# A change to a kernel

A Trainium2 kernel in raw Bass. Each change is traced through the code before it is run; then its result is given, and at the end why.

## The inputs

From the reference program:

~~~python
kernel_name = 'mk_seq_postln_d1_jaxref_r4_80e6c5'
~~~

The reference program's inputs, by name, type and shape:

~~~text
L0_attn_x: float32 [2, 2048, 256]
L0_attn_Wqkv: float32 [768, 256]
L0_attn_bqkv: float32 [768]
L0_attn_Wproj: float32 [256, 256]
L0_attn_bproj: float32 [256]
L0_attn_scale: float32 []
L0_ffn_w_fc: float32 [1024, 256]
L0_ffn_b_fc: float32 [1024]
L0_ffn_w_proj: float32 [256, 1024]
L0_ffn_b_proj: float32 [256]
~~~

## The kernel

This version passes the check below. Parts that the changes do not touch are left out, as marked.

~~~python
from contextlib import ExitStack
import concourse.bass as bass
from concourse import mybir
F32 = mybir.dt.float32
BF16 = mybir.dt.bfloat16
F16 = mybir.dt.float16
U32 = mybir.dt.uint32
U16 = mybir.dt.uint16
ALU = mybir.AluOpType
ACT = mybir.ActivationFunctionType
AX_X = mybir.AxisListType.X
P = 128
HEADS = 16
LN_EPS = 1e-5
DEN_EPS = 1e-3
BLOCK_K = 32
MANTISSA = 3
EXPONENT_BITS = 0x7F80
F16_STEP = 2.0 ** -24
PRODUCT_STEP = (2.0 ** -MANTISSA / F16_STEP) ** 2
BIAS = 127
TO_GRID = (2 * BIAS + MANTISSA - 24) << 7
def wait(engine, sem, value):
    if isinstance(value, int) and value <= 0:
        return
    engine.wait_ge(sem, value)
def block_kernel(nc, x, Wqkv, bqkv, Wproj, bproj, scale, w_fc, b_fc, w_pr, b_pr, out):
    BATCH, T, C = x.shape
    HID = w_fc.shape[0]
    CC = C // P
    TILES = 4
    TOK = TILES * P
    ROUNDS = T // TOK
    CHUNKS = BATCH * ROUNDS
    E = 3 * C // P
    HC = HID // P
    HALF = HID // 2
    HD = C // HEADS
    HPC = P // HD
    XB = C // BLOCK_K
    HB = HID // BLOCK_K
    NB = (HID + 2 * C) // P
    WARM_UP = 20
# ... lines 44 to 46 left out
    with ExitStack() as ctx:
        def sb(name, shape, dt=F32):
            return ctx.enter_context(nc.sbuf_tensor(name, shape, dt))
        def bank(name):
            return ctx.enter_context(nc.psum_tensor(name, [P, 512], F32))
        def sem(name):
            return ctx.enter_context(nc.semaphore(name))
# ... lines 54 to 62 left out
        w_fcT = sb("w_fcT", [P, CC, HID], BF16)
        w_prT = sb("w_prT", [P, HC, C], BF16)
        w_amax = sb("w_amax", [P, 2, HC * XB])
        w_inv = sb("w_inv", [P, 2, HC * XB], BF16)
        w_pow = sb("w_pow", [P, 2, HC * XB, 2], BF16)
        bqkv_sb = sb("bqkv_sb", [P, E])
        zbias = sb("zbias", [P, 4])
# ... lines 70 to 98 left out
        x1 = sb("x1", [P, 2, TILES, C])
        x_amax = sb("x_amax", [P, TILES * XB])
        x_inv = sb("x_inv", [P, TILES * XB], BF16)
        x_pow = sb("x_pow", [P, TILES * XB, 2], BF16)
        x_round = sb("x_round", [P, TILES * C], F16)
        xq = sb("xq", [P, TILES, C], BF16)
        xqT = sb("xqT", [P, CC, TOK], BF16)
        h = sb("h", [P, TILES, HID])
        h_amax = sb("h_amax", [P, TILES, HB])
        h_inv = sb("h_inv", [P, TILES, HB], BF16)
        h_pow = sb("h_pow", [P, TILES, HB, 2], BF16)
        h_round = sb("h_round", [P, 2, HID], F16)
        hq = sb("hq", [P, TILES, HID], BF16)
        hT = sb("hT", [P, 2, HC, P], BF16)
        r2 = sb("r2", [P, TILES, C])
        w_fc_sb = h[:, 0:2].rearrange("p t n -> p (t n)").rearrange("p (e c) -> p e c", c=C)
# ... lines 115 to 141 left out
        s_wT = sem("weightsT_ready")
        s_w_amax, s_w_exp, s_w_inv, s_w_round, s_wq = sem("w_amax_done"), sem("w_exponent_done"), sem("w_grid_ready"), sem("w_rounded"), sem("w_quantised")
        s_w_pow = sem("w_power_ready")
        s_w16_ps, s_w16 = sem("wq_transposed"), sem("wqT_ready")
# ... lines 146 to 156 left out
        s_kvsum = sem("kv_summed")
        s_qk = sem("qk_ready")
        s_num = sem("num_ready")
        s_den_ps = sem("den_in_psum")
        s_den = sem("den_clipped")
        s_rec = sem("rec_ready")
        s_recw = sem("rec_wide_ready")
        s_recb = sem("rec_broadcast")
        s_y = sem("y_ready")
        s_proj = sem("proj_in_psum")
        s_r1 = sem("residual1_ready")
        s_st1 = sem("stats1_ready")
        s_mv1 = sem("mean_var1_ready")
        s_ve1 = sem("vareps1_ready")
        s_rs1 = sem("rstd1_ready")
        s_sh1 = sem("shift1_ready")
        s_x1 = sem("x1_ready")
        s_xamax, s_xexp, s_xinv = sem("x_amax_done"), sem("x_exponent_done"), sem("x_grid_ready")
        s_xround = sem("x_rounded")
        s_xq = sem("xq_ready")
        s_xqT_ps, s_xqT = sem("xqT_in_psum"), sem("xqT_ready")
        s_h_ps = sem("h_in_psum")
        s_h = sem("h_ready")
        s_hamax, s_hexp, s_hinv = sem("h_amax_done"), sem("h_exponent_done"), sem("h_grid_ready")
        s_hround = sem("h_rounded")
        s_hq = sem("hq_ready")
        s_hT_ps, s_hT = sem("hT_in_psum"), sem("hT_ready")
        s_down = sem("down_in_psum")
        s_r2 = sem("residual2_ready")
        s_st2 = sem("stats2_ready")
        s_mv2 = sem("mean_var2_ready")
        s_ve2 = sem("vareps2_ready")
        s_rs2 = sem("rstd2_ready")
        s_sh2 = sem("shift2_ready")
        s_o = sem("out_ready")
        s_o_last = sem("last_out_ready")
        block = ctx.enter_context(nc.Block())
        def run(engine, step):
            with engine.Fori(0, ROUNDS - 1) as i:
                step((2 * i + 2, 0), (2 * i + 1, 1), (2 * i, 0))
                step((2 * i + 3, 1), (2 * i + 2, 0), (2 * i + 1, 1))
        @block.sync
        def _(sp):
            Wqkv_d = Wqkv.rearrange("(e p) c -> p e c", p=P)
            sp.dma_start(x_sb[:, 0], x_d[0, 0]).then_inc(s_x[0], 16)
            sp.dma_start(Wqkv_sb[:, 0:4], Wqkv_d[:, 0:4]).then_inc(s_wqk, 16)
            sp.dma_start(Wqkv_sb[:, 4:6], Wqkv_d[:, 4:6]).then_inc(s_wv, 16)
            sp.dma_start(w_fc_sb, w_fc.rearrange("(e p) c -> p e c", p=P)).then_inc(s_wfc, 16)
            sp.dma_start(w_pr_sb, w_pr.rearrange("(e p) c -> p e c", p=P)).then_inc(s_wpr, 16)
            sp.dma_start(x_sb[:, 1], x_d[1, 0]).then_inc(s_x[1], 16)
            def load(S, b, R):
                wait(sp, s_r1, 2 * S - 2)
                sp.dma_start(x_sb[:, b], x_d[b, bass.ds(R, 1)].rearrange("o p t c -> (o p) t c")).then_inc(s_x[b], 16)
            def store(S, b, R):
                wait(sp, s_o, S + 1)
                sp.dma_start(out_d[b, bass.ds(R, 1)].rearrange("o p t c -> (o p) t c"), o_sb[:, :, :]).then_inc(s_out, 16)
                wait(sp, s_out, 16 * S + 16)
                sp.sem_inc(s_ofree, 1)
            sp.wait_ge(s_bsplit, 5)
            sp.wait_ge(s_rows0, 1)
            for r in range(3):
                sp.dma_start(bias_rows[r:r + 1, 0:HID], b_part[:, r, 0:HC]).then_inc(s_brow, 16)
                sp.dma_start(bias_rows[r:r + 1, HID:HID + C], b_part[:, r, HC:HC + CC]).then_inc(s_brow, 16)
                sp.dma_start(bias_rows[r:r + 1, HID + C:], b_part[:, r, HC + CC:]).then_inc(s_brow, 16)
            sp.sem_inc(s_ofree, 1)
            load(2, 0, 1)
            with sp.Fori(0, ROUNDS - 2) as i:
                load(2 * i + 3, 1, i + 1)
                store(2 * i, 0, i)
                load(2 * i + 4, 0, i + 2)
                store(2 * i + 1, 1, i)
            load(CHUNKS - 1, 1, ROUNDS - 1)
            for n in range(CHUNKS - 4, CHUNKS - 1):
                store(n, n % 2, n // 2)
            for t in range(TILES):
                sp.wait_ge(s_o_last, t + 1)
                sp.dma_start(out_d[1, ROUNDS - 1, :, t], o_sb[:, t]).then_inc(s_out, 16)
            sp.wait_ge(s_out, 16 * (CHUNKS - 1 + TILES))
        @block.gpsimd
        def _(pool):
            nc.gpsimd.memset(ident[:, :], 0.0).then_inc(s_id, 1)
            pool.wait_ge(s_id, 1)
            nc.gpsimd.affine_select(out=ident[:, :], in_=ident[:, :], compare_op=ALU.not_equal, fill=1.0, base=0,
                                    pattern=[[-1, P]], channel_multiplier=1).then_inc(s_id, 1)
            nc.gpsimd.memset(minus_half[:, :], -0.5).then_inc(s_half, 1)
            pool.wait_ge(s_half, 1)
            def q_times_ksum(n, b, c):
                wait(pool, s_f[0], 2 * n + c + 1)
                wait(pool, s_ksum, 2 * n + c + 1)
                nc.gpsimd.tensor_tensor(qk[:, c], qf[:, c], ksum[:, b, c], ALU.mult).then_inc(s_qk, 1)
            def q_times_kvsum(n, b, c):
                wait(pool, s_kvsum, 2 * n + c + 1)
                nc.gpsimd.tensor_tensor(num[:, c], qf[:, c], kvsum[:, b, c], ALU.mult).then_inc(s_num, 1)
            def scale_shift(S, vareps, rstd, negmean, shift, s_ve, s_rs, s_sh):
                wait(pool, s_ve, S + 1)
                nc.gpsimd.tensor_tensor(rstd[:, :], vareps[:, :], minus_half[:, :], ALU.pow).then_inc(s_rs, 1)
                wait(pool, s_rs, S + 1)
                nc.gpsimd.tensor_tensor(shift[:, :], negmean[:, :], rstd[:, :], ALU.mult).then_inc(s_sh, 1)
            def round_x(S, b):
                wait(pool, s_xinv, S + 1)
                nc.gpsimd.tensor_tensor(x_round[:, :].rearrange("p (g j) -> p g j", j=BLOCK_K),
                                        x1[:, b].rearrange("p t (g j) -> p (t g) j", j=BLOCK_K),
                                        x_inv[:, :].unsqueeze(2).broadcast_to([P, TILES * XB, BLOCK_K]),
                                        ALU.mult).then_inc(s_xround, 1)
            def round_h(S, t):
                wait(pool, s_hinv, 4 * S + t + 1)
                if t >= 2:
                    wait(pool, s_hq, 4 * S + t - 1)
                nc.gpsimd.tensor_tensor(h_round[:, t % 2].rearrange("p (g j) -> p g j", j=BLOCK_K),
                                        h[:, t].rearrange("p (g j) -> p g j", j=BLOCK_K),
                                        h_inv[:, t].unsqueeze(2).broadcast_to([P, HB, BLOCK_K]),
                                        ALU.mult).then_inc(s_hround, 1)
            def round_w(n):
                w = (w_fc_sb, w_pr_sb)[n].rearrange("p e (g j) -> p (e g) j", j=BLOCK_K)
                wait(pool, s_w_inv, n + 1)
                if n == 1:
                    pool.wait_ge(s_wq, 1)
                nc.gpsimd.tensor_tensor(w_round.rearrange("p (g j) -> p g j", j=BLOCK_K), w,
                                        w_inv[:, n].unsqueeze(2).broadcast_to([P, HC * XB, BLOCK_K]),
                                        ALU.mult).then_inc(s_w_round, 1)
            def scale_shift_1(n):
                scale_shift(n, vareps1, rstd1, negmean1, shift1, s_ve1, s_rs1, s_sh1)
            def scale_shift_2(n):
                scale_shift(n, vareps2, rstd2, negmean2, shift2, s_ve2, s_rs2, s_sh2)
            round_w(0)
            q_times_ksum(0, 0, 0)
            q_times_ksum(0, 0, 1)
            q_times_kvsum(0, 0, 0)
            q_times_kvsum(0, 0, 1)
            round_w(1)
            scale_shift_1(0)
            round_x(0, 0)
            q_times_ksum(1, 1, 0)
            q_times_ksum(1, 1, 1)
            q_times_kvsum(1, 1, 0)
            q_times_kvsum(1, 1, 1)
            round_h(0, 0)
            round_h(0, 1)
            def step(A, B, C):
                n, b = C
                round_h(n, 2)
                n, b = B
                scale_shift_1(n)
                n, b = C
                round_h(n, 3)
                n, b = A
                q_times_ksum(n, b, 0)
                n, b = B
                round_x(n, b)
                n, b = A
                q_times_ksum(n, b, 1)
                q_times_kvsum(n, b, 0)
                n, b = C
                scale_shift_2(n)
                n, b = A
                q_times_kvsum(n, b, 1)
                n, b = B
                round_h(n, 0)
                round_h(n, 1)
            run(pool, step)
            scale_shift_1(7)
            round_h(6, 2)
            round_x(7, 1)
            round_h(6, 3)
            round_h(7, 0)
            round_h(7, 1)
            round_h(7, 2)
            scale_shift_2(6)
            round_h(7, 3)
            scale_shift_2(7)
        @block.scalar
        def _(act):
            act.dma_start(scale_sb[:, :], scale.rearrange("(o c) -> o c", o=1).broadcast_to([P, 1])).then_inc(s_scale, 16)
            with nc.allow_non_contiguous_dma(reason="768 biases, once"):
                act.dma_start(bqkv_sb[:, :], bqkv.rearrange("(e p) -> p e", p=P)).then_inc(s_bqkv, 16)
            act.dma_start(b_cols[:, HC:HC + CC], bproj.rearrange("(p j) -> p j", p=P)).then_inc(s_bias, 16)
            act.dma_start(b_cols[:, HC + CC:], b_pr.rearrange("(p j) -> p j", p=P)).then_inc(s_bias, 16)
            act.dma_start(b_cols[:, 0:HC], b_fc.rearrange("(p j) -> p j", p=P)).then_inc(s_bias, 16)
            act.dma_start(Wproj_sb[:, :, :], Wproj.rearrange("(e p) c -> p e c", p=P)).then_inc(s_wproj, 16)
            def copy_wqkT(c, ps):
                act.wait_ge(s_scale, 16)
                act.wait_ge(s_wT_ps, c + 1)
                nc.scalar.activation(WqkvT[:, c, 0:2 * C], ps[:, :], ACT.Copy, scale=scale_sb[:, 0:1]).then_inc(s_wT, 1)
            def copy_wvT():
                act.wait_ge(s_wT_ps, 3)
                nc.scalar.copy(WqkvT[:, :, 2 * C:3 * C], bbank[0][:, :].rearrange("p (c n) -> p c n", c=CC)).then_inc(s_wT, 1)
            def copy_xT(n, c, ps):
                wait(act, s_xT_ps, 2 * n + c + 1)
                nc.scalar.copy(xT[:, c], ps[:, :]).then_inc(s_xT, 1)
            def activate(n, a, c, ps):
                row = CC * a + c
                if isinstance(n, int) and n == 0:
                    act.wait_ge(s_zb, 3)
                wait(act, s_qkv[a], 2 * n + c + 1)
                wait(act, s_f[a], 2 * n + c - 1)
                nc.scalar.activation(expz[:, a, c], ps[:, :], ACT.Relu, bias=zbias_neg[:, row:row + 1], scale=-1.0).then_inc(s_relu[a], 1)
                wait(act, s_relu[a], 2 * n + c + 1)
                nc.scalar.activation(expz[:, a, c], expz[:, a, c], ACT.Exp, scale=-1.0).then_inc(s_z[a], 1)
            def gelu(n, t, half):
                wait(act, s_h_ps, 8 * n + 2 * t + half + 1)
                nc.scalar.activation(h[:, t, half * HALF:(half + 1) * HALF], hbank[half][:, :], ACT.Gelu).then_inc(s_h, 1)
            def copy_xqT(S):
                wait(act, s_xqT_ps, S + 1)
                nc.scalar.copy(xqT[:, :, :].rearrange("p c n -> p (c n)").bitcast(U32), tbank[:, :].bitcast(U32)).then_inc(s_xqT, 1)
            def copy_hT(S, t):
                wait(act, s_hT_ps, 4 * S + t + 1)
                if t >= 2:
                    wait(act, s_down, 4 * S + t - 1)
                nc.scalar.copy(hT[:, t % 2].rearrange("p c n -> p (c n)").bitcast(U32), tbank[:, :].bitcast(U32)).then_inc(s_hT, 1)
            def widen_rec(S):
                wait(act, s_rec, S + 1)
                nc.scalar.copy(rec_wide[:, :, :].rearrange("p t (h d) -> p (t h) d", d=HD),
                               rec[:, :, :].rearrange("p t h -> p (t h)").unsqueeze(2).broadcast_to([P, TILES * HEADS, HD])).then_inc(s_recw, 1)
            def normalise(dst, r, rstd, shift, s_done):
                for t in range(TILES):
                    last = nc.scalar.activation(dst[:, t], r[:, t], ACT.Identity, bias=shift[:, t:t + 1], scale=rstd[:, t:t + 1])
                last.then_inc(s_done, 1)
            def norm_2_last(n):
                wait(act, s_sh2, n + 1)
                wait(act, s_ofree, n + 1)
                for t in range(TILES):
                    nc.scalar.activation(o_sb[:, t], r2[:, t], ACT.Identity, bias=shift2[:, t:t + 1],
                                         scale=rstd2[:, t:t + 1]).then_inc(s_o_last, 1)
            def norm_1(S, b):
                wait(act, s_sh1, S + 1)
                normalise(x1[:, b], r1, rstd1, shift1, s_x1)
            def norm_2(S):
                wait(act, s_sh2, S + 1)
                wait(act, s_ofree, S + 1)
                normalise(o_sb, r2, rstd2, shift2, s_o)
            def copy_wprojT():
                act.wait_ge(s_wT_ps, 4)
                nc.scalar.copy(WprojT[:, :, :], tbank[:, :].rearrange("p (c n) -> p c n", c=CC)).then_inc(s_wT, 1)
            def copy_w_fcT(half):
                act.wait_ge(s_w16_ps, half + 1)
                nc.scalar.copy(w_fcT[:, half].bitcast(U32), hbank[half][:, :].bitcast(U32)).then_inc(s_w16, 1)
            def copy_w_prT(half):
                act.wait_ge(s_w16_ps, half + 3)
                nc.scalar.copy(w_prT[:, half * 4:half * 4 + 4].rearrange("p c n -> p (c n)").bitcast(U32),
                               hbank[half][:, :].bitcast(U32)).then_inc(s_w16, 1)
# ... lines 397 to 410 left out
            copy_wprojT()
            activate(1, 1, 0, abank[0])
            activate(1, 0, 0, abank[0])
            norm_1(0, 0)
            copy_w_prT(0)
            activate(1, 1, 1, abank[1])
            activate(1, 0, 1, abank[0])
            copy_xqT(0)
            copy_w_prT(1)
            gelu(0, 0, 0)
            gelu(0, 0, 1)
            widen_rec(1)
            gelu(0, 1, 0)
            gelu(0, 1, 1)
            def step(A, B, C):
                n, b = C
                gelu(n, 2, 0)
                n, b = A
                copy_xT(n, 0, abank[0])
                n, b = C
                gelu(n, 2, 1)
                n, b = A
                copy_xT(n, 1, abank[1])
                n, b = C
                gelu(n, 3, 0)
                copy_hT(n, 0)
                gelu(n, 3, 1)
                n, b = A
                activate(n, 1, 0, abank[0])
                n, b = C
                copy_hT(n, 1)
                n, b = A
                activate(n, 0, 0, abank[1])
                n, b = B
                norm_1(n, b)
                n, b = A
                activate(n, 1, 1, abank[1])
                n, b = C
                copy_hT(n, 2)
                n, b = A
                activate(n, 0, 1, abank[0])
                n, b = C
                copy_hT(n, 3)
                n, b = B
                copy_xqT(n)
                gelu(n, 0, 0)
                gelu(n, 0, 1)
                n, b = A
                widen_rec(n)
                n, b = B
                gelu(n, 1, 0)
                gelu(n, 1, 1)
                n, b = C
                norm_2(n)
            run(act, step)
            gelu(6, 2, 0)
            gelu(6, 2, 1)
            copy_hT(6, 0)
            norm_1(7, 1)
            copy_hT(6, 1)
            gelu(6, 3, 0)
            gelu(6, 3, 1)
            copy_xqT(7)
            gelu(7, 0, 0)
            gelu(7, 0, 1)
            gelu(7, 1, 0)
            gelu(7, 1, 1)
            copy_hT(6, 2)
            gelu(7, 2, 0)
            gelu(7, 2, 1)
            copy_hT(6, 3)
            gelu(7, 3, 0)
            gelu(7, 3, 1)
            copy_hT(7, 0)
            norm_2(6)
            copy_hT(7, 1)
            copy_hT(7, 2)
            copy_hT(7, 3)
            norm_2_last(7)
        @block.vector
        def _(dve):
            nc.vector.memset(ones_row[:, :], 1.0)
            nc.vector.memset(ksum[:, :, :, TOK - 1:TOK], 0.0)
            nc.vector.memset(kvsum[:, :, :, TOK - 1:TOK], 0.0)
            nc.vector.memset(bias_rows[:, :].bitcast(U32), 0).then_inc(s_rows0, 1)
            nc.vector.memset(ones_k[:, :], 1.0).then_inc(s_masks, 1)
            dve.wait_ge(s_id, 2)
            nc.vector.tensor_copy(ident16[:, :], ident[:, :]).then_inc(s_masks, 1)
            nc.vector.reduce_sum(headmask[:, :], ident[:, :].rearrange("p (h d) -> p h d", d=HD), AX_X).then_inc(s_masks, 1)
            dve.wait_ge(s_scale, 16)
            dve.wait_ge(s_bqkv, 16)
            nc.vector.tensor_scalar(zbias[:, :], bqkv_sb[:, 0:4], scale_sb[:, 0:1], None, ALU.mult).then_inc(s_zb, 1)
            dve.wait_ge(s_zb, 1)
            nc.vector.tensor_scalar(zbias1[:, :], zbias[:, :], 1.0, None, ALU.add).then_inc(s_zb, 1)
            nc.vector.tensor_scalar(zbias_neg[:, :], zbias[:, :], -1.0, None, ALU.mult).then_inc(s_zb, 1)
            def split_biases():
                dve.wait_ge(s_bias, 48)
                src = b_cols
                for r in range(3):
                    nc.vector.tensor_copy(b_part[:, r], src[:, :]).then_inc(s_bsplit, 1)
                    if r < 2:
                        dve.wait_ge(s_bsplit, 2 * r + 1)
                        nc.vector.tensor_tensor(b_rest[:, :], src[:, :], b_part[:, r], ALU.subtract).then_inc(s_bsplit, 1)
                        dve.wait_ge(s_bsplit, 2 * r + 2)
                    src = b_rest
            def powers(amax, pow2, inv, groups, s_amax, s_pow, s_inv, n):
                top = amax.bitcast(U16).rearrange("p (g o) -> p g o", o=2)[:, :, 1:2]
                wait(dve, s_amax, n)
                nc.vector.tensor_scalar(pow2.bitcast(U16), top.broadcast_to([P, groups, 2]), EXPONENT_BITS, None,
                                        ALU.bitwise_and).then_inc(s_pow, 1)
                wait(dve, s_pow, n)
                nc.vector.tensor_scalar(inv.bitcast(U16), pow2.bitcast(U16)[:, :, 0], -1.0, float(TO_GRID),
                                        ALU.mult, ALU.add).then_inc(s_inv, 1)
            def times_power(dst, src, pow2, groups):
                pairs = BLOCK_K // 2
                return nc.vector.tensor_tensor(dst.rearrange("p (g j o) -> p g j o", j=pairs, o=2),
                                               src.rearrange("p (g j o) -> p g j o", j=pairs, o=2),
                                               pow2.unsqueeze(2).broadcast_to([P, groups, pairs, 2]), ALU.mult)
            def w_exponents(n):
                w, w_sem = ((w_fc_sb, s_wfc), (w_pr_sb, s_wpr))[n]
                w = w.rearrange("p e (g j) -> p (e g) j", j=BLOCK_K)
                dve.wait_ge(w_sem, 16)
                nc.vector.tensor_reduce(w_amax[:, n], w, AX_X, ALU.max, apply_absolute_value=True).then_inc(s_w_amax, 1)
                powers(w_amax[:, n], w_pow[:, n], w_inv[:, n], HC * XB, s_w_amax, s_w_exp, s_w_inv, n + 1)
                dve.wait_ge(s_w_inv, n + 1)
                nc.vector.tensor_scalar(w_pow[:, n], w_pow[:, n], PRODUCT_STEP, None, ALU.mult).then_inc(s_w_pow, 1)
            def quantise_w(n):
                dve.wait_ge(s_w_round, n + 1)
                dve.wait_ge(s_w_pow, n + 1)
                times_power(w_q[n], w_round, w_pow[:, n], HC * XB).then_inc(s_wq, 1)
            def feature(n, a, c, ps):
                dst = (qf, kf)[a]
                row = CC * a + c
                wait(dve, s_z[a], 2 * n + c + 1)
                if a == 0:
                    wait(dve, s_num, 2 * n + c - 1)
                nc.vector.scalar_tensor_tensor(dst[:, c], ps[:, :], zbias1[:, row:row + 1], expz[:, a, c], ALU.add, ALU.max).then_inc(s_f[a], 1)
            def multiply_kv(n, c, ps):
                wait(dve, s_kvsum, 2 * n + c - 1)
                wait(dve, s_qkv[2], 2 * n + c + 1)
                wait(dve, s_f[1], 2 * n + c + 1)
                nc.vector.scalar_tensor_tensor(kv[:, c], ps[:, :], bqkv_sb[:, 4 + c:5 + c], kf[:, c], ALU.add, ALU.mult).then_inc(s_kv, 1)
            def sum_k(n, b, c):
                wait(dve, s_f[1], 2 * n + c + 1)
                nc.vector.tensor_tensor_scan(ksum[:, b, c], ones_row[:, :], kf[:, c], ksum[:, b, c, TOK - 1:TOK],
                                             ALU.mult, ALU.add).then_inc(s_ksum, 1)
            def sum_kv(n, b, c):
                wait(dve, s_kv, 2 * n + c + 1)
                nc.vector.tensor_tensor_scan(kvsum[:, b, c], ones_row[:, :], kv[:, c], kvsum[:, b, c, TOK - 1:TOK],
                                             ALU.mult, ALU.add).then_inc(s_kvsum, 1)
            def denominator(S):
                wait(dve, s_den_ps, S + 1)
                nc.vector.tensor_scalar(den[:, :], den_ps, DEN_EPS, None, ALU.max).then_inc(s_den, 1)
                wait(dve, s_den, S + 1)
                nc.vector.reciprocal(rec[:, :, :].rearrange("p t h -> p (t h)"), den[:, :]).then_inc(s_rec, 1)
            def attention_out(n, c):
                wait(dve, s_recb, 2 * n + c + 1)
                wait(dve, s_num, 2 * n + c + 1)
                nc.vector.tensor_tensor(y[:, c], num[:, c], bbank[1 - c][:, :], ALU.mult).then_inc(s_y, 1)
            def residual_1(n, b, g):
                wait(dve, s_proj, 2 * n + g + 1)
                nc.vector.tensor_tensor(r1[:, 2 * g:2 * g + 2].rearrange("p t c -> p (t c)"), bbank[1 - g][:, :],
                                        x_sb[:, b, 2 * g:2 * g + 2].rearrange("p t c -> p (t c)"), ALU.add).then_inc(s_r1, 1)
            def mean_var(S, r, stats, mv, negmean, vareps, s_r, n_r, s_st, s_mv, s_ve):
                wait(dve, s_r, n_r)
                for t in range(TILES):
                    last = nc.vector.bn_stats(stats[:, t], r[:, t])
                last.then_inc(s_st, 1)
                wait(dve, s_st, S + 1)
                mean_e, m2_e, mean_o, m2_o = (stats[:, :, n] for n in (1, 2, 4, 5))
                nc.vector.tensor_tensor(mv[:, 0], mean_e, mean_o, ALU.add)
                nc.vector.tensor_tensor(mv[:, 1], mean_e, mean_o, ALU.subtract)
                nc.vector.scalar_tensor_tensor(mv[:, 2], m2_e, C * LN_EPS, m2_o, ALU.add, ALU.add).then_inc(s_mv, 1)
                wait(dve, s_mv, 2 * S + 1)
                nc.vector.tensor_scalar(negmean[:, :], mv[:, 0], -0.5, None, ALU.mult)
                nc.vector.scalar_tensor_tensor(mv[:, 3], mv[:, 1], 0.25, mv[:, 1], ALU.mult, ALU.mult).then_inc(s_mv, 1)
                wait(dve, s_mv, 2 * S + 2)
                nc.vector.scalar_tensor_tensor(vareps[:, :], mv[:, 2], 1.0 / C, mv[:, 3], ALU.mult, ALU.add).then_inc(s_ve, 1)
            def x_exponents(S, b):
                wait(dve, s_x1, S + 1)
                nc.vector.tensor_reduce(x_amax[:, :], x1[:, b].rearrange("p t (g j) -> p (t g) j", j=BLOCK_K), AX_X,
                                        ALU.max, apply_absolute_value=True).then_inc(s_xamax, 1)
                powers(x_amax[:, :], x_pow[:, :, :], x_inv[:, :], TILES * XB, s_xamax, s_xexp, s_xinv, S + 1)
            def quantise_x(S):
                wait(dve, s_xround, S + 1)
                times_power(xq[:, :, :].rearrange("p t c -> p (t c)"), x_round[:, :], x_pow[:, :, :], TILES * XB).then_inc(s_xq, 1)
            def h_exponents(S, t):
                wait(dve, s_h, 8 * S + 2 * t + 2)
                nc.vector.tensor_reduce(h_amax[:, t], h[:, t].rearrange("p (g j) -> p g j", j=BLOCK_K), AX_X,
                                        ALU.max, apply_absolute_value=True).then_inc(s_hamax, 1)
                powers(h_amax[:, t], h_pow[:, t], h_inv[:, t], HB, s_hamax, s_hexp, s_hinv, 4 * S + t + 1)
            def quantise_h(S, t):
                wait(dve, s_hround, 4 * S + t + 1)
                times_power(hq[:, t], h_round[:, t % 2], h_pow[:, t], HB).then_inc(s_hq, 1)
            def residual_2(S, b, t):
                if isinstance(S, int) and t == 0:
                    wait(dve, s_o, S)
                wait(dve, s_down, 4 * S + t + 1)
                nc.vector.tensor_tensor(r2[:, t], down_ps, x1[:, b, t], ALU.add).then_inc(s_r2, 1)
            def mean_var_1(n):
                mean_var(n, r1, stats1, mv1, negmean1, vareps1, s_r1, 2 * n + 2, s_st1, s_mv1, s_ve1)
            def mean_var_2(n):
                mean_var(n, r2, stats2, mv2, negmean2, vareps2, s_r2, 4 * n + 4, s_st2, s_mv2, s_ve2)
            w_exponents(0)
            split_biases()
            feature(0, 1, 0, abank[0])
            feature(0, 1, 1, abank[1])
            sum_k(0, 0, 0)
            feature(0, 0, 0, abank[0])
            feature(0, 0, 1, abank[1])
            sum_k(0, 0, 1)
            quantise_w(0)
            multiply_kv(0, 0, abank[0])
            multiply_kv(0, 1, abank[1])
            sum_kv(0, 0, 0)
            denominator(0)
            sum_kv(0, 0, 1)
            attention_out(0, 0)
            attention_out(0, 1)
            feature(1, 1, 0, abank[0])
            w_exponents(1)
            feature(1, 0, 0, abank[0])
            multiply_kv(1, 0, abank[1])
            residual_1(0, 0, 0)
            residual_1(0, 0, 1)
            mean_var_1(0)
            quantise_w(1)
            x_exponents(0, 0)
            feature(1, 1, 1, abank[1])
            feature(1, 0, 1, abank[0])
            sum_k(1, 1, 0)
            sum_kv(1, 1, 0)
            quantise_x(0)
            sum_k(1, 1, 1)
            multiply_kv(1, 1, abank[1])
            denominator(1)
            sum_kv(1, 1, 1)
            h_exponents(0, 0)
            attention_out(1, 0)
            attention_out(1, 1)
            h_exponents(0, 1)
            quantise_h(0, 0)
            def step(A, B, C):
                n, b = C
                h_exponents(n, 2)
                n, b = B
                residual_1(n, b, 0)
                n, b = C
                quantise_h(n, 1)
                h_exponents(n, 3)
                n, b = B
                residual_1(n, b, 1)
                mean_var_1(n)
                n, b = C
                residual_2(n, b, 0)
                n, b = A
                feature(n, 1, 0, abank[0])
                n, b = C
                quantise_h(n, 2)
                n, b = A
                feature(n, 0, 0, abank[1])
                multiply_kv(n, 0, abank[0])
                n, b = C
                residual_2(n, b, 1)
                n, b = A
                sum_k(n, b, 0)
                n, b = B
                x_exponents(n, b)
                n, b = C
                quantise_h(n, 3)
                n, b = A
                feature(n, 1, 1, abank[1])
                feature(n, 0, 1, abank[0])
                sum_k(n, b, 1)
                n, b = B
                quantise_x(n)
                n, b = C
                residual_2(n, b, 2)
                n, b = A
                multiply_kv(n, 1, abank[1])
                sum_kv(n, b, 0)
                n, b = C
                residual_2(n, b, 3)
                mean_var_2(n)
                n, b = A
                denominator(n)
                sum_kv(n, b, 1)
                n, b = B
                h_exponents(n, 0)
                n, b = A
                attention_out(n, 0)
                attention_out(n, 1)
                n, b = B
                h_exponents(n, 1)
                quantise_h(n, 0)
            run(dve, step)
            residual_1(7, 1, 0)
            residual_1(7, 1, 1)
            mean_var_1(7)
            h_exponents(6, 2)
            quantise_h(6, 1)
            x_exponents(7, 1)
            quantise_h(6, 2)
            residual_2(6, 0, 0)
            quantise_x(7)
            residual_2(6, 0, 1)
            h_exponents(6, 3)
            h_exponents(7, 0)
            quantise_h(6, 3)
            h_exponents(7, 1)
            residual_2(6, 0, 2)
            h_exponents(7, 2)
            residual_2(6, 0, 3)
            quantise_h(7, 0)
            mean_var_2(6)
            quantise_h(7, 1)
            h_exponents(7, 3)
            quantise_h(7, 2)
            residual_2(7, 1, 0)
            quantise_h(7, 3)
            residual_2(7, 1, 1)
            residual_2(7, 1, 2)
            residual_2(7, 1, 3)
            mean_var_2(7)
        @block.tensor
        def _(pe):
            pe.wait_ge(s_id, 2)
            for _ in range(WARM_UP):
                nc.tensor.transpose(dbank[:, 0:P], ident[:, :], ident[:, :])
            def transpose_wqk(c, ps):
                pe.wait_ge(s_wqk, 16)
                for e in range(4):
                    last = nc.tensor.transpose(ps[:, e * P:(e + 1) * P], Wqkv_sb[:, e, c * P:(c + 1) * P], ident[:, :])
                last.then_inc(s_wT_ps, 1)
            def transpose_wv():
                pe.wait_ge(s_wv, 16)
                for c in range(CC):
                    for e in range(2):
                        last = nc.tensor.transpose(bbank[0][:, c * C + e * P:c * C + (e + 1) * P],
                                                   Wqkv_sb[:, 4 + e, c * P:(c + 1) * P], ident[:, :])
                last.then_inc(s_wT_ps, 1)
            def transpose_x(n, b, c, ps):
                wait(pe, s_x[b], 8 * (n - b) + 16)
                for t in range(TILES):
                    last = nc.tensor.transpose(ps[:, t * P:(t + 1) * P], x_sb[:, b, t, c * P:(c + 1) * P], ident[:, :])
                last.then_inc(s_xT_ps, 1)
            def project(n, a, c, ps):
                if isinstance(n, int) and n == 0:
                    pe.wait_ge(s_wT, 3)
                wait(pe, s_xT, 2 * n + 2)
                e = CC * a + c
                for k in range(CC):
                    last = nc.tensor.matmul(ps[:, :], WqkvT[:, k, e * P:(e + 1) * P], xT[:, k], start=(k == 0), stop=(k == CC - 1))
                last.then_inc(s_qkv[a], 1)
            def denominators(n):
                if isinstance(n, int) and n == 0:
                    pe.wait_ge(s_masks, 3)
                wait(pe, s_qk, 2 * n + 2)
                for t in range(TILES):
                    for c in range(CC):
                        at = t * HEADS + c * HPC
                        last = nc.tensor.matmul(den_ps[:, at:at + HPC], qk[:, c, t * P:(t + 1) * P], headmask[:, :],
                                                start=True, stop=True)
                last.then_inc(s_den_ps, 1)
            def transpose_rec(n, c):
                wait(pe, s_recw, n + 1)
                for t in range(TILES):
                    last = nc.tensor.transpose(bbank[1 - c][:, t * P:(t + 1) * P], rec_wide[:, t, c * P:(c + 1) * P], ident[:, :])
                last.then_inc(s_recb, 1)
            def project_out(n, g):
                if isinstance(n, int) and n == 0:
                    pe.wait_ge(s_wT, 4)
                    pe.wait_ge(s_brow, 9 * 16)
                wait(pe, s_y, 2 * n + 2)
                for t in (2 * g, 2 * g + 1):
                    dst = bbank[1 - g][:, (t % 2) * C:(t % 2 + 1) * C]
                    nc.tensor.matmul(dst, ones_k[:, :], bias_rows[:, HID:HID + C], start=True, stop=False)
                    for c in range(CC):
                        last = nc.tensor.matmul(dst, y[:, c, t * P:(t + 1) * P], WprojT[:, c], start=False, stop=(c == CC - 1))
                last.then_inc(s_proj, 1)
            def transpose_xq(n):
                wait(pe, s_xq, n + 1)
                for c in range(CC):
                    for t in range(TILES):
                        last = nc.tensor.transpose(t16[:, c * TOK + t * P:c * TOK + (t + 1) * P], xq[:, t, c * P:(c + 1) * P], ident16[:, :])
                last.then_inc(s_xqT_ps, 1)
            def up(n, t, half):
                if isinstance(n, int) and n == 0:
                    pe.wait_ge(s_w16, 4)
                    pe.wait_ge(s_brow, 9 * 16)
                wait(pe, s_xqT, n + 1)
                cols = slice(half * HALF, (half + 1) * HALF)
                nc.tensor.matmul(hbank[half][:, :], ones_k[:, :], bias_rows[:, cols], start=True, stop=False)
                for c in range(CC):
                    last = nc.tensor.matmul(hbank[half][:, :], xqT[:, c, t * P:(t + 1) * P], w_fcT[:, c, cols],
                                            start=False, stop=(c == CC - 1))
                last.then_inc(s_h_ps, 1)
            def transpose_hq(n, t):
                wait(pe, s_hq, 4 * n + t + 1)
                for c in range(HC):
                    last = nc.tensor.transpose(t16[:, c * P:(c + 1) * P], hq[:, t, c * P:(c + 1) * P], ident16[:, :])
                last.then_inc(s_hT_ps, 1)
            def down(n, t):
                nc.tensor.matmul(down_ps, ones_k[:, :], bias_rows[:, HID + C:], start=True, stop=False)
                wait(pe, s_hT, 4 * n + t + 1)
                for c in range(HC):
                    last = nc.tensor.matmul(down_ps, hT[:, t % 2, c], w_prT[:, c], start=False, stop=(c == HC - 1))
                last.then_inc(s_down, 1)
            def transpose_wproj():
                pe.wait_ge(s_wproj, 16)
                for c in range(CC):
                    for e in range(CC):
                        last = nc.tensor.transpose(tbank[:, c * C + e * P:c * C + (e + 1) * P], Wproj_sb[:, e, c * P:(c + 1) * P], ident[:, :])
                last.then_inc(s_wT_ps, 1)
            def transpose_w_fc(c):
                pe.wait_ge(s_masks, 3)
                pe.wait_ge(s_wq, 1)
                ps = hbank[c][:, :].bitcast(BF16)
                for e in range(HC):
                    last = nc.tensor.transpose(ps[:, e * P:(e + 1) * P], w_q[0][:, e * C + c * P:e * C + (c + 1) * P], ident16[:, :])
                last.then_inc(s_w16_ps, 1)
            def transpose_w_pr(half):
                pe.wait_ge(s_wq, 2)
                ps = hbank[half][:, :].bitcast(BF16)
                for n in range(4):
                    for e in range(CC):
                        hc = half * 4 + n
                        last = nc.tensor.transpose(ps[:, n * C + e * P:n * C + (e + 1) * P], w_q[1][:, e * HID + hc * P:e * HID + (hc + 1) * P], ident16[:, :])
                last.then_inc(s_w16_ps, 1)
# ... lines 840 to 1050 left out
_INS = ['L0_attn_x', 'L0_attn_Wqkv', 'L0_attn_bqkv', 'L0_attn_Wproj', 'L0_attn_bproj', 'L0_attn_scale',
        'L0_ffn_w_fc', 'L0_ffn_b_fc', 'L0_ffn_w_proj', 'L0_ffn_b_proj']
def kernel(**inputs):
# ... lines 1054 to 1059 left out
    for name in _INS:
# ... lines 1061 to 1064 left out
        args.append(nc.dram_tensor(f"in_{name}_dram", a.shape, _mybir.dt.from_np(a.dtype), kind="ExternalInput").ap())
    shape = inputs['L0_attn_x'].shape
    args.append(nc.dram_tensor("out_dram", shape, _mybir.dt.float32, kind="ExternalOutput").ap())
# ... lines 1068 to 1071 left out
~~~

## The check

Each version is built for the chip and then run in the instruction-level simulator with its race detector on. The run must end, and the outputs must be finite and agree with the reference within bounds. A version can fail by a data race, a semaphore race, a deadlock, NaN or inf, wrong values, a read of memory that it has not written, or a refusal by the build. The simulator fills memory that was never written with NaN and refuses most reads of bytes that still belong to an earlier tile. The race detector takes semaphore waits and drains, with what follows from them, as order. Queue order serves between TensorE's matmuls and transposes, except in the row-tile case below; on another engine it does not order a compute instruction's write after an earlier compute instruction's read, whatever the distance. It also counts as data races, when nothing orders them, two engines on one PSUM bank and 32-partition quadrant, reads included; two matmuls from different row tiles of one tiling mode into one bank and quadrant; and two Pool instructions in which different Q7 cores both read or both write the same 16 partitions, the cores being counted from each operand's start partition. A wait on an engine's compute instruction covers its earlier compute instructions. Most reads of SBUF or PSUM bytes last written under another tensor's name are refused, padding included.

## Change 1, to the kernel above

~~~diff
--- before.py
+++ after.py
@@ -259,7 +259,7 @@
                                         x_inv[:, :].unsqueeze(2).broadcast_to([P, TILES * XB, BLOCK_K]),
                                         ALU.mult).then_inc(s_xround, 1)
             def round_h(S, t):
-                wait(pool, s_hinv, 4 * S + t + 1)
+                wait(pool, s_hinv, 2 * S + t // 2 + 1)
                 if t >= 2:
                     wait(pool, s_hq, 4 * S + t - 1)
                 nc.gpsimd.tensor_tensor(h_round[:, t % 2].rearrange("p (g j) -> p g j", j=BLOCK_K),
@@ -513,9 +513,9 @@
                         nc.vector.tensor_tensor(b_rest[:, :], src[:, :], b_part[:, r], ALU.subtract).then_inc(s_bsplit, 1)
                         dve.wait_ge(s_bsplit, 2 * r + 2)
                     src = b_rest
-            def powers(amax, pow2, inv, groups, s_amax, s_pow, s_inv, n):
+            def powers(amax, pow2, inv, groups, s_amax, n_amax, s_pow, s_inv, n):
                 top = amax.bitcast(U16).rearrange("p (g o) -> p g o", o=2)[:, :, 1:2]
-                wait(dve, s_amax, n)
+                wait(dve, s_amax, n_amax)
                 nc.vector.tensor_scalar(pow2.bitcast(U16), top.broadcast_to([P, groups, 2]), EXPONENT_BITS, None,
                                         ALU.bitwise_and).then_inc(s_pow, 1)
                 wait(dve, s_pow, n)
@@ -531,7 +531,7 @@
                 w = w.rearrange("p e (g j) -> p (e g) j", j=BLOCK_K)
                 dve.wait_ge(w_sem, 16)
                 nc.vector.tensor_reduce(w_amax[:, n], w, AX_X, ALU.max, apply_absolute_value=True).then_inc(s_w_amax, 1)
-                powers(w_amax[:, n], w_pow[:, n], w_inv[:, n], HC * XB, s_w_amax, s_w_exp, s_w_inv, n + 1)
+                powers(w_amax[:, n], w_pow[:, n], w_inv[:, n], HC * XB, s_w_amax, n + 1, s_w_exp, s_w_inv, n + 1)
                 dve.wait_ge(s_w_inv, n + 1)
                 nc.vector.tensor_scalar(w_pow[:, n], w_pow[:, n], PRODUCT_STEP, None, ALU.mult).then_inc(s_w_pow, 1)
             def quantise_w(n):
@@ -590,7 +590,7 @@
                 wait(dve, s_x1, S + 1)
                 nc.vector.tensor_reduce(x_amax[:, :], x1[:, b].rearrange("p t (g j) -> p (t g) j", j=BLOCK_K), AX_X,
                                         ALU.max, apply_absolute_value=True).then_inc(s_xamax, 1)
-                powers(x_amax[:, :], x_pow[:, :, :], x_inv[:, :], TILES * XB, s_xamax, s_xexp, s_xinv, S + 1)
+                powers(x_amax[:, :], x_pow[:, :, :], x_inv[:, :], TILES * XB, s_xamax, S + 1, s_xexp, s_xinv, S + 1)
             def quantise_x(S):
                 wait(dve, s_xround, S + 1)
                 times_power(xq[:, :, :].rearrange("p t c -> p (t c)"), x_round[:, :], x_pow[:, :, :], TILES * XB).then_inc(s_xq, 1)
@@ -598,7 +598,10 @@
                 wait(dve, s_h, 8 * S + 2 * t + 2)
                 nc.vector.tensor_reduce(h_amax[:, t], h[:, t].rearrange("p (g j) -> p g j", j=BLOCK_K), AX_X,
                                         ALU.max, apply_absolute_value=True).then_inc(s_hamax, 1)
-                powers(h_amax[:, t], h_pow[:, t], h_inv[:, t], HB, s_hamax, s_hexp, s_hinv, 4 * S + t + 1)
+            def h_powers(S, pair):
+                t = slice(2 * pair, 2 * pair + 2)
+                powers(h_amax[:, t].rearrange("p t g -> p (t g)"), h_pow[:, t].rearrange("p t g o -> p (t g) o"),
+                       h_inv[:, t].rearrange("p t g -> p (t g)"), 2 * HB, s_hamax, 4 * S + 2 * pair + 2, s_hexp, s_hinv, 2 * S + pair + 1)
             def quantise_h(S, t):
                 wait(dve, s_hround, 4 * S + t + 1)
                 times_power(hq[:, t], h_round[:, t % 2], h_pow[:, t], HB).then_inc(s_hq, 1)
@@ -649,6 +652,7 @@
             attention_out(1, 0)
             attention_out(1, 1)
             h_exponents(0, 1)
+            h_powers(0, 0)
             quantise_h(0, 0)
             def step(A, B, C):
                 n, b = C
@@ -658,6 +662,7 @@
                 n, b = C
                 quantise_h(n, 1)
                 h_exponents(n, 3)
+                h_powers(n, 1)
                 n, b = B
                 residual_1(n, b, 1)
                 mean_var_1(n)
@@ -702,6 +707,7 @@
                 attention_out(n, 1)
                 n, b = B
                 h_exponents(n, 1)
+                h_powers(n, 0)
                 quantise_h(n, 0)
             run(dve, step)
             residual_1(7, 1, 0)
@@ -715,9 +721,11 @@
             quantise_x(7)
             residual_2(6, 0, 1)
             h_exponents(6, 3)
+            h_powers(6, 1)
             h_exponents(7, 0)
             quantise_h(6, 3)
             h_exponents(7, 1)
+            h_powers(7, 0)
             residual_2(6, 0, 2)
             h_exponents(7, 2)
             residual_2(6, 0, 3)
@@ -725,6 +733,7 @@
             mean_var_2(6)
             quantise_h(7, 1)
             h_exponents(7, 3)
+            h_powers(7, 1)
             quantise_h(7, 2)
             residual_2(7, 1, 0)
             quantise_h(7, 3)
~~~

### Trace

1. The hunks, in order:
- `round_h` on Pool: the wait on `s_hinv` goes from `4 * S + t + 1` to `2 * S + t // 2 + 1`. It guards reads of `h_inv[:, t]`.
- `powers`: a new parameter `n_amax` for the wait on `s_amax`; `n` still counts `s_pow` and `s_inv`.
- `w_exponents`: passes `n + 1` as `n_amax`.
- `x_exponents`: passes `S + 1` as `n_amax`.
- `h_exponents`: loses its `powers` call. A new `h_powers(S, pair)` makes `h_pow` and `h_inv` for two tiles at once; semaphores `s_hamax`, `s_hexp`, `s_hinv`.
- DVE prologue: `h_powers(0, 0)` after `h_exponents(0, 1)`.
- DVE `step`: `h_powers(n, 1)` after `h_exponents(n, 3)` for C, and `h_powers(n, 0)` after `h_exponents(n, 1)` for B.
- DVE tail: `h_powers(6, 1)`, `h_powers(7, 0)` and `h_powers(7, 1)`, each after the second tile of its pair.

2. Sizes. `hbank` has 512 columns and `gelu` fills HALF from it, so HID = 1024 and HB = 32. The tail names chunks 6 and 7 and BATCH is 2 by the `b` values, so CHUNKS = 8 and ROUNDS = 4. `run` loops i = 0, 1, 2. The steps take (A, B, C) = (2,1,0), (3,2,1), (4,3,2), (5,4,3), (6,5,4), (7,6,5).

3. `powers` for w and x: `n_amax` equals `n` at both callers (`n + 1` and `S + 1`), so every wait is as before. That closes those hunks.

4. Operands of `h_powers`. `h_amax[:, 2:4]` is [P, 2, 32] fp32, and merging t and g gives 64 contiguous values. Bitcast to U16 gives 128, and `(g o)` with o = 2 gives [P, 64, 2]; `[:, :, 1:2]` broadcasts to [P, 64, 2]. `h_pow[:, t]` merges to [P, 64, 2] and `h_inv[:, t]` to [P, 64]. `groups` is `2 * HB` = 64, so the shapes agree. All are in SBUF on DVE with the same opcodes as before.

5. Counts. `s_hamax` still rises once per tile: after `h_exponents(S, 2*pair + 1)` it stands at 4S + 2 pair + 2, which is the wait in `h_powers`. `s_hexp` and `s_hinv` rise once per pair, to 2S + pair + 1. For S = 0 pair 0 that is 1, for S = 3 pair 1 it is 8, for S = 7 pair 1 it is 16. Pool's wait gives 1 for (0,0) and (0,1), 8 for (3,2) and (3,3), 16 for (7,3). The numbers match, provided each `h_powers` is issued ahead of whatever depends on it.

6. Prologue. DVE: `h_exponents(0, 0)`, `attention_out`, `h_exponents(0, 1)`, `h_powers(0, 0)` raising `s_hinv` to 1, then `quantise_h(0, 0)` waiting `s_hround` >= 1. Pool's `round_h(0, 0)` waits `s_hinv` >= 1. The producer precedes the consumer's wait, so this place closes.

7. First `step`, C = 0, B = 1. DVE: `h_exponents(0, 2)`, `residual_1(1, b, 0)`, `quantise_h(0, 1)` waiting `s_hround` >= 2. Pool's `round_h(0, 1)` needs only `s_hinv` >= 1, so that is met. Next `h_exponents(0, 3)` waits `s_h` >= 8, and `h_powers(0, 1)` sets `s_hinv` to 2. Pool opens its step with `round_h(0, 2)` waiting 2, then `scale_shift_1(1)`, whose `s_ve1` comes from `mean_var_1(1)`, after `h_powers` on DVE. Does DVE need a later Pool result before `h_powers(0, 1)`? Its printed waits there are `s_h`, `s_proj`, and `s_hround` at 2. Pool's part of that is already issued ahead of `round_h(0, 2)`. The PE order in `step` is left out, but the DVE and ACT orders around these two calls are unchanged. `quantise_h(0, 2)`, waiting `s_hround` >= 3, sits after `h_powers(0, 1)`. No cycle shows.

8. Reuse in a middle trip, C = 3. `h_powers(3, 1)` overwrites `h_inv[:, 2:4]`, which Pool read in `round_h(2, 2)` and `round_h(2, 3)`. DVE waited `s_hround` >= 12 in `quantise_h(2, 3)`, so those reads are over. `h_pow[:, 2:4]` was read by `quantise_h(2, 2)` and `quantise_h(2, 3)`. Is that read complete before the write? `h_exponents(3, 3)` waits `s_h` >= 32, from `gelu(3, 3, 1)`, which ACT issues after `copy_hT(3, 0)`; that waits the transpose of `hq`, which waits `s_hq` >= 13, past `quantise_h(2, 3)`. Ordered. `h_amax[:, 2]`, written by `h_exponents(3, 2)`, was read by `h_powers(2, 1)`; DVE's `quantise_h(2, 2)` waited on Pool's round, which waited the `s_hinv` of that `powers`. Ordered too.

9. Last `step`, A = 7, B = 6, C = 5. `h_powers(5, 1)` brings `s_hinv` to 12 and `h_powers(6, 0)` to 13. Then `quantise_h(6, 0)` waits `s_hround` >= 25. Pool ends its step with `round_h(6, 0)` and `round_h(6, 1)`, both waiting 13, which brings `s_hround` to 26. The loop leaves `s_hinv` = 13 and `s_hround` = 26.

10. The tail uses a different order from the step. DVE: `residual_1(7, 1, 0)`, `residual_1(7, 1, 1)`, `mean_var_1(7)`, `h_exponents(6, 2)`, `quantise_h(6, 1)`, `x_exponents(7, 1)`, `quantise_h(6, 2)`, `residual_2(6, 0, 0)`, `quantise_x(7)`, `residual_2(6, 0, 1)`, `h_exponents(6, 3)`, `h_powers(6, 1)`. Here tile 2 is quantised ahead of tile 3's maximum. Can `quantise_h(6, 2)` proceed? It waits `s_hround` >= 4*6 + 2 + 1 = 27.

11. The 27th increment comes from `round_h(6, 2)`, second on Pool's tail after `scale_shift_1(7)`. That call waits `s_hinv` >= 2*6 + 1 + 1 = 14. Value 14 comes only from `h_powers(6, 1)`, which DVE issues after `quantise_h(6, 2)`. DVE cannot pass its wait at 27, and Pool cannot pass its wait at 14. Does another increment of `s_hinv` exist? Only `h_powers` passes `s_hinv`, and 13 calls have run. Does another increment of `s_hround` exist ahead? Pool's next, `round_h(6, 3)`, is behind the blocked one. Before the change `h_exponents(6, 2)` itself raised `s_hinv` for tile 2, which kept this order live. The wait is circular on any timing.

12. Later tail places, briefly. `quantise_h(6, 3)`, `quantise_h(7, 1)` and `quantise_h(7, 2)` come after their own pair's `h_powers`: `h_powers(7, 0)` precedes `quantise_h(7, 0)`, and `h_powers(7, 1)` precedes `quantise_h(7, 2)`. Only tile (6, 2) is out of order.

13. Weighing. The shapes and counts are consistent, and the in-loop reuse traced in step 8 is ordered, so no fault of build or race was found earlier. The cycle between DVE at `quantise_h(6, 2)` and Pool at `round_h(6, 2)` depends on printed lines alone and holds on every schedule. The run should advance through the loop and then stop in the tail: a deadlock is forecast.

Verdict before the run: it deadlocks (chance of passing: 2 in 100).

### Result

The version deadlocked.

~~~text
DeadlockException: Deadlock detected!
simulate(): machine quiescent with 29 timeline(s) still parked — deadlock:
  core 0 I-1212: parked on SemWait { wait: SyncWait { sync_type: semaphore, id: 171, ant_name: Some("h_rounded"), wait_mode: sem_ge_imm, wait_value: Some(27), wait_reg: None }, receive_overhead_ns: 7 }
  core 0 I-150: parked on SemWait { wait: SyncWait { sync_type: semaphore, id: 182, ant_name: Some("out_ready"), wait_mode: sem_ge_imm, wait_value: Some(7), wait_reg: None }, receive_overhead_ns: 0 }
  core 0 I-2125: parked on SemWait { wait: SyncWait { sync_type: semaphore, id: 176, ant_name: Some("residual2_ready"), wait_mode: sem_ge_imm, wait_value: Some(25), wait_reg: None }, receive_overhead_ns: 29 }
[cut]
~~~

## Trying a fix

Step 11 found this fault. The `h_rounded` wait for 27, I-1212, is DVE in `quantise_h(6, 2)`, while Pool's `round_h(6, 2)` needs `s_hinv` 14 from `h_powers(6, 1)`. Pool must also run `round_x(7, 1)` first, because `quantise_x(7)` precedes those powers.

~~~diff
--- before.py
+++ after.py
@@ -316,6 +316,6 @@
             run(pool, step)
             scale_shift_1(7)
+            round_x(7, 1)
             round_h(6, 2)
-            round_x(7, 1)
             round_h(6, 3)
             round_h(7, 0)
@@ -717,10 +717,10 @@
             quantise_h(6, 1)
             x_exponents(7, 1)
-            quantise_h(6, 2)
             residual_2(6, 0, 0)
             quantise_x(7)
-            residual_2(6, 0, 1)
             h_exponents(6, 3)
             h_powers(6, 1)
+            quantise_h(6, 2)
+            residual_2(6, 0, 1)
             h_exponents(7, 0)
             quantise_h(6, 3)
~~~

`round_x(7, 1)` now needs only `x_exponents(7, 1)`, and `h_powers(6, 1)` raises `s_hinv` to 14 before `quantise_h(6, 2)` waits. `gelu(6, 3, 1)` precedes `copy_xqT(7)` and `copy_hT(6, 2)` on ACT, so it likely needs nothing from the moved quantisation. Before `round_h(7, 0)`, the wait for 15 still covers both earlier readers of `h_round`. The left-out PE tail is the main risk; counts and space are unchanged, so passing is likely. Chance of passing: 88 in 100.

The patched version passed the check.

The run confirms that the tail no longer deadlocks and that no further fault shows in the checker; nothing ran on a chip. The patch breaks two cycles: the one of step 11, and one in which DVE waits in `quantise_x(7)` for `round_x(7, 1)`, which Pool had queued behind `round_h(6, 2)`, while `h_powers(6, 1)` stands behind `quantise_x(7)`. The patch cures the fault and keeps both tiles in one `h_powers`. It gives up quantising tile (6, 2) ahead of tile (6, 3)'s maximum. Neither hunk was tested alone; by the printed waits either alone would leave one of the two cycles. The forecast guessed at the left-out TensorE tail, as it said. No other printed place needs mending.

## Why change 1 failed

The rule comes from the code's waits: on engines that run in order, a wait must not stand ahead of the call that its own producer waits for. The passing kernel kept this tail alive because `h_exponents(6, 2)` called `powers` itself and raised `s_hinv` for tile 2 alone. On a chip (not run) the cycle would hang too; the Trainium skill's page on debugging hangs lists unsatisfiable semaphore waits as a cause.

The trace in hindsight. Steps 10 and 11 decided it, and the recount agrees with them.

Step 7 rested partly on the left-out TensorE order in `step`. The passing run of the patched version settles that doubt for the checker, along with the operands of step 4 and the reuse of step 8. Step 12 is right that (6, 2) is the only tile quantised ahead of its powers, but it missed the second cycle, through `quantise_x(7)` and `round_x(7, 1)`, which the first one hid in the run.

To carry over. When one batched call replaces per-tile signals, check every hand-ordered prologue and tail as well as the loop: neither a consumer of the pair's first tile, nor a call queued behind such a consumer, may be waited for, on the producing engine, ahead of the batched call.
